# A change to a kernel

A Trainium2 kernel in Tile for eight cores. Each change is traced through the code before it is run; then its result is given, and at the end why.

## The inputs

From the reference program:

~~~python
kernel_name = 'mk_xattn_ffn_d1_seqx_r4_86066b'
~~~

The reference program's inputs, by name, type and shape, before any split over the cores:

~~~text
x: bfloat16 [4, 512, 512]
ctx_1024: bfloat16 [4, 512, 256]
L0_xattn_Wq: bfloat16 [128, 256]
L0_xattn_bq: bfloat16 [128]
L0_xattn_Wk: bfloat16 [128, 256]
L0_xattn_bk: bfloat16 [128]
L0_ffn_w1: bfloat16 [2048, 512]
L0_ffn_b1: bfloat16 [2048]
L0_ffn_w2: bfloat16 [512, 2048]
L0_ffn_b2: bfloat16 [512]
~~~

## The kernel

This version passes the check below.

~~~python
from concourse import bass, mybir
from concourse.libnrt import PhysicalAddress, get_dma_mask_from_physical, logical_to_physical_core_id
from concourse.masks import make_identity
ALL = ("core_a", "core_b", "hbm")
BF = mybir.dt.bfloat16
F32 = mybir.dt.float32
ALU = mybir.AluOpType
ACTF = mybir.ActivationFunctionType
AX = mybir.AxisListType
ENG = mybir.EngineType
EPS = 1e-5
def input_shard_spec():
    return {
        "x": (("core_a", "core_b"), "hbm", None),
        "ctx_1024": (("core_a", "core_b"), None, None),
        "L0_ffn_w1": (ALL, None),
        "L0_ffn_w2": (None, ALL),
    }
def peer_phys(arm, rank):
    return logical_to_physical_core_id(arm.logical - arm.logical % 8 + rank, arm.node_id_4, trn_type="TRN2")
def route(arm, rank):
    phys = peer_phys(arm, rank)
    pa = PhysicalAddress.from_phys(phys, node_id=arm.node_id_4)
    return dict(pid=pa.pnc, routing_id=pa.rid, dma_engine_mask=get_dma_mask_from_physical(int(arm) % 128, phys))
def kernel(tc, ins, outs):
    nc = tc.nc
    G = [list(range(8))]
    x, ctx = ins["x"], ins["ctx_1024"]
    wq, wk = ins["L0_xattn_Wq"], ins["L0_xattn_Wk"]
    bq = ins["L0_xattn_bq"]
    w1, w2, b1, b2 = ins["L0_ffn_w1"], ins["L0_ffn_w2"], ins["L0_ffn_b1"], ins["L0_ffn_b2"]
    out = outs[0].rearrange("b s d -> (b s) d").rearrange("(r t p) d -> t p r d", t=2, p=128)
    V, A, P, T = nc.vector, nc.scalar, nc.gpsimd, nc.tensor
    CH = [(0, 0, 256), (0, 256, 512), (1, 0, 256), (1, 256, 512)]
    PARTS = [(0, 0, 128), (1, 0, 128), (2, 0, 32), (2, 32, 80), (2, 80, 128)]
    PARTS += [(3, 0, 32), (3, 32, 80), (3, 80, 128)]
    with tc.sbuf_pool(name="sb", bufs=1) as sb, tc.psum_pool(name="ps", bufs=1) as psp, tc.manual_schedule():
        def bank(i, dt=F32):
            return psp.tile([128, 512 if dt == F32 else 1024], dt, name=f"bank{i}", tag=f"bank{i}")
        def S(shape, dt, name):
            return sb.tile(shape, dt, name=name)
        c_sb, wqk = S([128, 4, 256], BF, "c_sb"), S([128, 2, 256], BF, "wqk")
        w1_sb, w2_sb, x_sb = S([128, 2, 512], BF, "w1_sb"), S([128, 4, 256], BF, "w2_sb"), S([128, 2, 512], BF, "x_sb")
        brow, bqs, b2_sb = S([16, 128], BF, "brow"), S([128, 1], BF, "bqs"), S([128, 512], BF, "b2_sb")
        zw = S([128, 128], BF, "zw")
        ident, nident = S([128, 128], BF, "ident"), S([128, 128], BF, "nident")
        scl = S([128, 128], F32, "scl")
        half = S([128, 2], F32, "half")
        tiny = S([128, 2], F32, "tiny")
        asum = [S([128, w + 1], F32, f"asum{w}") for w in range(2)]
        asall = [S([128, 8, w + 1], F32, f"asall{w}") for w in range(2)]
        W1h = [S([128, 8, 256], BF, f"W1h_{i}") for i in range(2)]
        W1 = [None, S([128, 8, 512], BF, "W1_1")]
        W2 = [S([128, 8, 512], BF, f"W2_{j}") for j in range(2)]
        rT = [S([128, 4, 128], BF, f"rT{m}") for m in range(2)]
        yo = S([128, 512], BF, "yo")
        ys = [S([128, 8, b - a], BF, f"ys{i}") for i, (t, a, b) in enumerate(CH)]
        cv = ctx[0].rearrange("(t p) c -> p t c", p=128)
        A.dma_start(out=c_sb[:, 2:4, :], in_=cv[:, 2:4, :])
        nc.sync.dma_start(out=c_sb[:, 0:2, :], in_=cv[:, 0:2, :])
        nc.sync.dma_start(out=wqk[:, 0, :], in_=wq[:, :])
        nc.sync.dma_start(out=wqk[:, 1, :], in_=wk[:, :])
        xv = x[0].rearrange("(t p) d -> p t d", p=128)
        nc.sync.dma_start(out=x_sb[:, 0, :], in_=xv[:, 0, :])
        nc.sync.dma_start(out=w1_sb[:], in_=w1.rearrange("(j p) d -> p j d", p=128))
        nc.sync.dma_start(out=x_sb[:, 1, :], in_=xv[:, 1, :])
        nc.sync.dma_start(out=w2_sb[:], in_=w2.rearrange("(o p) f -> p o f", p=128))
        V.memset(zw[:], 0.0)
        V.memset(tiny[:], 0.0)
        make_identity(nc, ident[:])
        P.dma_start(out=bqs[:], in_=bq.rearrange("(p o) -> p o", o=1))
        nel = 2048 * 512
        P.dma_start(out=brow[:], in_=b1.rearrange("(t p) -> t p", p=128))
        V.memset(scl[:], 0.5 / nel)
        V.memset(half[:], -0.5)
        V.tensor_scalar(out=nident[:], in0=ident[:], scalar1=-1.0, scalar2=None, op0=ALU.mult)
        A.activation(out=tiny[:, 1:2], in_=tiny[:, 0:1], func=ACTF.Exp)
        misc = bank(7)
        hp0 = bank(6)
        warm = hp0[:, 0:128]
        wkp, b1p = misc[:, 128:130], misc[:, 144:160]
        thp = [misc[:, 160:168], hp0[:, 256:272]]
        def heat(n):
            for _ in range(n):
                T.matmul(warm, lhsT=zw[:], rhs=zw[:], start=True, stop=True)
        def tr(dst, src):
            T.transpose(out=dst, in_=src, identity=ident[:])
        with tc.collective(
            replica_groups=G,
            shared_outs=[t[:] for t in (*asall, *W1h, W1[1], *W2, *rT, *ys)],
            sems=11 + len(PARTS),
        ) as cc:
            s = cc.sems
            pat = "R p f -> S p R f"
            heat(19)
            ct = S([128, 2, 512], BF, "ct")
            def ctrans(h):
                ctp = bank(4 * h, BF)
                ctv = ctp[:, 0:512].rearrange("p (c n) -> p c n", c=2)
                for c in range(2):
                    for t in range(2):
                        tr(ctv[:, c, t * 128 : (t + 1) * 128], c_sb[:, 2 * h + t, c * 128 : (c + 1) * 128])
                V.tensor_copy(out=ct[:, :, h * 256 : h * 256 + 256], in_=ctv)
            ctrans(0)
            ctrans(1)
            mp, up = [bank(1), bank(2)], [bank(3), None]
            msb = [S([128, 256], BF, f"msb{c}") for c in range(2)]
            for c in range(2):
                T.matmul(
                    mp[c][:, 0:256], lhsT=wqk[:, 0, c * 128 : (c + 1) * 128], rhs=wqk[:, 1, :], start=True, stop=True
                )
                A.copy(out=msb[c][:], in_=mp[c][:, 0:256])
            for c in range(2):
                T.matmul(
                    wkp[:, c : c + 1], lhsT=wqk[:, 1, c * 128 : (c + 1) * 128], rhs=bqs[:], start=True, stop=True
                )
            wkb = S([128, 2], F32, "wkb")
            V.tensor_copy(out=wkb[:], in_=wkp)
            heat(3)
            st = S([128, 2, 2, 6], F32, "st")
            mvx = S([128, 2, 2], F32, "mvx")
            V.bn_stats(out=st[:, 0, 0, :], in_=x_sb[:, 0, :])
            up[1] = bank(4)
            for arm in tc.SwitchCoreId([ENG.PE], n=128):
                h = arm.logical % 2
                for m in range(2):
                    for c in range(2):
                        for e_ in range(2):
                            T.matmul(
                                up[m][:, e_ * 128 : (e_ + 1) * 128], lhsT=msb[c][:, e_ * 128 : (e_ + 1) * 128],
                                rhs=ct[:, c, (2 * h + m) * 128 : (2 * h + m + 1) * 128], start=(c == 0 and e_ == 0), stop=(c == 1),
                                skip_group_check=True,
                            )
            junk = S([128, 1024], BF, "junk")
            def abs_sum(src, dst):
                A.activation(out=junk[:, 0 : src.shape[1]], in_=src, func=ACTF.Abs, accum_out=dst)
            def exchange_sums(w):
                cc.remote_dma_broadcast_einops(asall[w][:], asum[w][:], remote_sem=s[w], repeat=pat)
                cc.wait_inc(s[w], 16, acquire=[asall[w][:]])
            uT = S([128, 2, 2, 128], BF, "uT")
            for m in range(2):
                V.tensor_tensor(
                    out=uT[:, m], in0=up[m][:, 0:256].rearrange("p (e q) -> p e q", e=2),
                    in1=wkb[:].rearrange("p (e o) -> p e o", o=1).broadcast_to([128, 2, 128]), op=ALU.add,
                )
            V.bn_stats(out=st[:, 1, 0, :], in_=x_sb[:, 1, 0:256])
            w2v = w2_sb[:].rearrange("p o f -> p (o f)")
            abs_sum(w1_sb[:].rearrange("p j d -> p (j d)"), asum[0][:])
            exchange_sums(0)
            P.dma_start(out=b2_sb[:], in_=b2.rearrange("(o p) -> o p", o=1).broadcast_to([128, 512]))
            abs_sum(w2v[:, 0:512], asum[1][:, 0:1])
            e = [bank(0), bank(1)]
            for m in range(2):
                for c in range(2):
                    T.matmul(e[m][:], lhsT=uT[:, m, c, :], rhs=ct[:, c, :], start=(c == 0), stop=(c == 1))
            xtp = bank(5, BF)
            xT = S([128, 4, 256], BF, "xT")
            for n in range(4):
                for t in range(2):
                    tr(xtp[:, n * 256 + t * 128 : n * 256 + (t + 1) * 128], x_sb[:, t, n * 128 : (n + 1) * 128])
            nmax, ssum, rsum = S([128, 2], F32, "nmax"), S([128, 2], F32, "ssum"), S([128, 2], F32, "rsum")
            pe_ = [S([128, 512], BF, f"pe{m}") for m in range(2)]
            pn = [S([128, 512], BF, f"pn{m}") for m in range(2)]
            pT = [S([128, 4, 128], BF, f"pT{m}") for m in range(2)]
            for m in range(2):
                V.tensor_reduce(out=nmax[:, m : m + 1], in_=e[m][:], axis=AX.X, op=ALU.max, negate=True)
                A.activation(
                    out=pe_[m][:], in_=e[m][:], func=ACTF.Exp, bias=nmax[:, m : m + 1], scale=1.0,
                    accum_out=ssum[:, m : m + 1],
                )
            A.copy(out=xT[:].rearrange("p n l -> p (n l)"), in_=xtp[:])
            abs_sum(w2v[:, 512:1024], asum[1][:, 1:2])
            T.matmul(b1p, lhsT=brow[:], rhs=ident[0:16, 0:16], start=True, stop=True)
            b1T = S([128, 16], F32, "b1T")
            r2p = bank(4, BF)
            for j in range(2):
                for o in range(4):
                    tr(r2p[:, (j * 4 + o) * 128 : (j * 4 + o + 1) * 128], w2_sb[:, o, j * 128 : (j + 1) * 128])
            r2T = S([128, 1024], BF, "r2T")
            A.activation(out=tiny[:, 1:2], in_=scl[:, 0:1], func=ACTF.Sqrt)
            T.matmul(thp[0], lhsT=scl[:], rhs=asall[0][:].rearrange("p r c -> p (r c)"), start=True, stop=True)
            heat(9)
            th = [S([128, 1], F32, f"th{w}") for w in range(2)]
            trs = [S([128, 1], F32, f"trs{w}") for w in range(2)]
            def scale_p(m):
                V.tensor_scalar(out=pn[m][:], in0=pe_[m][:], scalar1=rsum[:, m : m + 1], scalar2=None, op0=ALU.mult)
            def ptrans(m):
                ptp = bank(2 + m, BF)
                for n in range(4):
                    tr(ptp[:, n * 128 : (n + 1) * 128], pn[m][:, n * 128 : (n + 1) * 128])
                V.tensor_copy(out=pT[m][:].rearrange("p n m -> p (n m)"), in_=ptp[:, 0:512])
            gl = [[[S([128, 512], BF, f"gl{w}{i}{j}") for j in range(2)] for i in range(2)] for w in range(2)]
            q = [[S([128, 512], BF, f"q{w}_{j}") for j in range(2)] for w in range(2)]
            raw = [w1_sb[:].rearrange("p j d -> p (j d)"), w2_sb[:].rearrange("p o f -> p (o f)")]
            def qgt(w, j):
                c = slice(j * 512, j * 512 + 512)
                V.tensor_scalar(out=gl[w][0][j][:], in0=raw[w][:, c], scalar1=th[w][:], scalar2=None, op0=ALU.is_gt)
            def qlt(w, j):
                c = slice(j * 512, j * 512 + 512)
                V.tensor_scalar(
                    out=gl[w][1][j][:], in0=raw[w][:, c], scalar1=-1.0, scalar2=th[w][:], op0=ALU.mult, op1=ALU.is_gt
                )
            def qtrans(w, j, b, ks=(0, 1, 2, 3)):
                qp = bank(b)
                for k in ks:
                    for i, idn in enumerate((ident, nident)):
                        T.matmul(
                            qp[:, k * 128 : (k + 1) * 128], lhsT=gl[w][i][j][:, k * 128 : (k + 1) * 128], rhs=idn[:],
                            start=(i == 0), stop=(i == 1),
                        )
                return qp
            def wsend(dst, src, sem):
                cc.remote_dma_broadcast_einops(dst[:], src[:], remote_sem=sem, repeat=pat)
                cc.wait_inc(sem, 16, acquire=[dst[:]])
            vx, rx, sx = S([128, 2], F32, "vx"), S([128, 2], F32, "rx"), S([128, 2], F32, "sx")
            ex, nb = S([128, 2], F32, "ex"), S([128, 2], F32, "nb")
            V.reciprocal(out=rsum[:, 0:1], in_=ssum[:, 0:1])
            scale_p(0)
            V.bn_stats(out=st[:, 1, 1, :], in_=x_sb[:, 1, 256:512])
            V.tensor_reduce(out=trs[0][:], in_=thp[0], axis=AX.X, op=ALU.add)
            V.reciprocal(out=rsum[:, 1:2], in_=ssum[:, 1:2])
            scale_p(1)
            ptrans(0)
            V.tensor_scalar(out=th[0][:], in0=trs[0][:], scalar1=0.5e-8, scalar2=None, op0=ALU.max)
            V.bn_aggr(out=mvx[:, 0, :], in_=st[:, 0, 0])
            V.bn_aggr(out=mvx[:, 1, :], in_=st[:, 1])
            heat(2)
            ptrans(1)
            V.tensor_scalar(out=vx[:], in0=mvx[:, :, 1], scalar1=EPS, scalar2=None, op0=ALU.add)
            P.tensor_tensor(out=rx[:], in0=vx[:], in1=half[:], op=ALU.pow)
            qgt(0, 0)
            qlt(0, 0)
            V.tensor_tensor(out=sx[:], in0=vx[:], in1=rx[:], op=ALU.mult)
            for arm in tc.SwitchCoreId([ENG.Pool]):
                me = arm.logical % 8
                for m in range(2):
                    cc.remote_dma(rT[m][:], pT[m][:], remote_sem=s[6 + m], local_sem=s[8], **route(arm, me ^ 1))
            for m in range(2):
                cc.wait_inc(s[6 + m], 16, acquire=[rT[m][:]])
            xs = [S([128, 512], BF, f"xs{t}") for t in range(2)]
            def scale_x(eng, t):
                eng.tensor_scalar(out=xs[t][:], in0=x_sb[:, t, :], scalar1=sx[:, t : t + 1], scalar2=None, op0=ALU.mult)
            scale_x(V, 0)
            exchange_sums(1)
            scale_x(P, 1)
            qgt(0, 1)
            qlt(0, 1)
            V.tensor_scalar(out=ex[:], in0=vx[:], scalar1=EPS, scalar2=None, op0=ALU.mult)
            def qsend1(i):
                qp = qtrans(0, 0, 5, (2 * i, 2 * i + 1))
                c = slice(i * 256, i * 256 + 256)
                A.copy(out=q[0][0][:, c], in_=qp[:, c])
                wsend(W1h[i], q[0][0][:, c], s[9 + i])
            z = [[bank(0), bank(2)], [bank(1), bank(3)]]
            stz = S([128, 2, 2, 6], F32, "stz")
            mvz, rz = S([128, 2, 2], F32, "mvz"), S([128, 2], F32, "rz")
            zc = [[S([128, 256], BF, f"zc{t}{m}") for m in range(2)] for t in range(2)]
            dz = [S([128, 128], BF, f"dz{t}") for t in range(2)]
            xnT = [S([128, 128], BF, f"xnT{k}") for k in range(2)]
            xn2 = [S([128, 2, 128], BF, f"xn2_{i}") for i in range(3)]
            def xk(t, k):
                return xnT[k][:] if 2 * t + k // 2 == 0 else xn2[2 * t + k // 2 - 1][:, k % 2, :]
            def mcols(ap, m):
                return ap.rearrange("p (h g c) -> p h g c", h=2, g=2)[:, :, m, :]
            def zv(t, m):
                return z[t][m][:, 0:256].rearrange("p (h c) -> p h c", h=2)
            def zmm(h, src, t, m, start, stop=False):
                for n in range(4):
                    T.matmul(
                        zv(t, m)[:, h], lhsT=xT[:, n, t * 128 : (t + 1) * 128], rhs=src[m][:, n, :],
                        start=(start and n == 0), stop=(stop and n == 3), skip_group_check=True,
                    )
            def zown(parts):
                for arm in tc.SwitchCoreId([ENG.PE], n=128):
                    for t, m in parts:
                        zmm(arm.logical % 2, pT, t, m, True)
            def zskip(t, m, stop=False):
                T.matmul(
                    zv(t, m), lhsT=ident[:], rhs=mcols(xs[t][:], m), start=False, stop=stop, skip_group_check=True
                )
            def zpeer(t, m):
                for arm in tc.SwitchCoreId([ENG.PE], n=128):
                    zmm(1 - arm.logical % 2, rT, t, m, False, True)
            def bnz(t, m):
                V.bn_stats(out=stz[:, t, m, :], in_=z[t][m][:, 0:256])
            def ln_head(t):
                V.bn_aggr(out=mvz[:, t, :], in_=stz[:, t])
                V.tensor_tensor(out=rz[:, t : t + 1], in0=mvz[:, t, 1:2], in1=ex[:, t : t + 1], op=ALU.add)
                V.reciprocal(out=rz[:, t : t + 1], in_=rz[:, t : t + 1])
            def center(t, m, on_dve=False):
                o = zc[t][m][:].rearrange("p (h c) -> p h c", h=2)
                if on_dve:
                    V.tensor_scalar(
                        out=o, in0=zv(t, m), scalar1=mvz[:, t, 0:1], scalar2=-1.0, op0=ALU.subtract, op1=ALU.mult
                    )
                else:
                    A.activation(out=o, in_=zv(t, m), func=ACTF.Identity, bias=mvz[:, t, 0:1], scale=-1.0)
            def ln_diag(t):
                A.activation(out=dz[t][:], in_=ident[:], func=ACTF.Sqrt, scale=rz[:, t : t + 1])
            def xmm(dst, t, k):
                T.matmul(
                    dst, lhsT=zc[t][k % 2][:, k // 2 * 128 : (k // 2 + 1) * 128], rhs=dz[t][:], start=True, stop=True
                )
            def xpair(t, i, b, copy):
                tp = bank(b)
                for k in (2 * i, 2 * i + 1):
                    xmm(tp[:, k % 2 * 128 : (k % 2 + 1) * 128], t, k)
                copy(out=xn2[2 * t + i - 1][:].rearrange("p k l -> p (k l)"), in_=tp[:, 0:256])
            zown(((0, 0), (1, 0), (0, 1)))
            qsend1(0)
            A.copy(out=r2T[:], in_=r2p[:])
            for arm in tc.SwitchCoreId([ENG.PE], n=128):
                zmm(1 - arm.logical % 2, rT, 0, 0, False)
                zskip(0, 0, True)
                zskip(0, 1)
                zmm(1 - arm.logical % 2, rT, 0, 1, False, True)
            bnz(0, 0)
            V.tensor_copy(out=b1T[:], in_=b1p)
            qsend1(1)
            bnz(0, 1)
            qp1 = qtrans(0, 1, 7)
            zskip(1, 0)
            zpeer(1, 0)
            zown(((1, 1),))
            zskip(1, 1)
            ln_head(0)
            center(0, 0)
            ln_diag(0)
            center(0, 1, True)
            bnz(1, 0)
            raw[1] = r2T[:]
            T.matmul(thp[1], lhsT=scl[:], rhs=asall[1][:].rearrange("p r c -> p (r c)"), start=True, stop=True)
            V.tensor_reduce(out=trs[1][:], in_=thp[1], axis=AX.X, op=ALU.add)
            V.tensor_scalar(out=th[1][:], in0=trs[1][:], scalar1=0.5e-8, scalar2=None, op0=ALU.max)
            V.tensor_tensor(out=nb[:], in0=mvx[:, :, 0], in1=rx[:], op=ALU.mult)
            A.copy(out=q[0][1][:], in_=qp1[:])
            wsend(W1[1], q[0][1], s[3])
            for k, copy in enumerate((A.copy, V.tensor_copy)):
                tp = bank(4 + k)
                xmm(tp[:, 0:128], 0, k)
                copy(out=xnT[k][:], in_=tp[:, 0:128])
            zpeer(1, 1)
            xpair(0, 1, 7, A.copy)
            bnz(1, 1)
            ln_head(1)
            center(1, 0)
            ln_diag(1)
            center(1, 1, True)
            A.activation(out=tiny[:, 1:2], in_=tiny[:, 0:1], func=ACTF.Gelu)
            hT = S([128, 2, 16, 128], BF, "hT")
            def w1t(j, r, k):
                if j == 0:
                    return W1h[k // 2][:, r, k % 2 * 128 : (k % 2 + 1) * 128]
                return W1[1][:, r, k * 128 : (k + 1) * 128]
            def mm1(t, j, gs, banks, split=False, between=None):
                hp = [hp0 if b == "hp0" else bank(b) for b in banks]
                for ks in ((0, 1), (2, 3)) if split else ((0, 1, 2, 3),):
                    for i, g in enumerate(gs):
                        for r in range(4):
                            if between is not None and ks == (2, 3) and i == 1 and r == 0:
                                between()
                            for k in ks:
                                T.matmul(
                                    hp[i][:, r * 128 : (r + 1) * 128], lhsT=w1t(j, g * 4 + r, k),
                                    rhs=xk(t, k), start=(k == 0 and (r == 0 or not split)), stop=(k == 3),
                                    skip_group_check=True,
                                )
                for i, g in enumerate(gs):
                    for q_ in range(4):
                        r = g * 4 + q_
                        A.activation(
                            out=hT[:, t, j * 8 + r, :], in_=hp[i][:, q_ * 128 : (q_ + 1) * 128], func=ACTF.Gelu,
                            bias=b1T[:, r * 2 + j : r * 2 + j + 1], scale=-1.0,
                        )
            def mm2(c, j):
                t, a, b = CH[c]
                for i in range(2) if c == 3 else (None,):
                    c0, c1 = ((a, a + 192), (a + 192, b))[i] if c == 3 else (a, b)
                    o = (y[3][i] if c == 3 else y[c])[:, 0 : c1 - c0]
                    for r in range(8):
                        T.matmul(
                            o, lhsT=hT[:, t, j * 8 + r, :], rhs=W2[j][:, r, c0:c1],
                            start=(j == 0 and r == 0), stop=(j == 1 and r == 7),
                        )
                    if c == 3 and j == 1:
                        V.tensor_add(out=yo[:, c0:c1], in0=o, in1=x1b[:, t, c0:c1])
            def addy(c):
                t, a, b = CH[c]
                V.tensor_add(out=yo[:, a:b] if t else ys[c][:, 0], in0=y[c][:, 0 : b - a], in1=x1b[:, t, a:b])
            def emit(parts):
                for arm in tc.SwitchCoreId([ENG.Pool, ENG.SP, ENG.Activation]):
                    me = arm.logical % 8
                    for i in parts:
                        c, p0, p1 = PARTS[i]
                        t, a, b = CH[c]
                        if me:
                            cc.remote_dma(ys[c][p0:p1, me], yo[p0:p1, a:b] if t else ys[c][p0:p1, 0], remote_sem=s[11 + i], **route(arm, 0))
                        else:
                            n = sum(
                                get_dma_mask_from_physical(peer_phys(arm, r), int(arm) % 128).bit_count()
                                for r in range(1, 8)
                            )
                            cc.wait_inc(s[11 + i], n, acquire=[ys[c][p0:p1, 1:8]])
                            nc.sync.dma_start(out=out[t][p0:p1, t:, a:b], in_=ys[c][p0:p1, t:])
                    if not me and t:
                        P.dma_start(out=out[1][:, 0, :], in_=yo[:])
            def qsend2(j):
                V.tensor_sub(out=q[1][j][:], in0=gl[1][0][j][:], in1=gl[1][1][j][:])
                wsend(W2[j], q[1][j], s[4 + j])
            def second_tile():
                qgt(1, 0)
                qlt(1, 0)
                xpair(1, 0, 4, V.tensor_copy)
                xpair(1, 1, 7, V.tensor_copy)
            mm1(0, 0, (0, 1), ("hp0", 5), split=True, between=second_tile)
            qsend2(0)
            qgt(1, 1)
            qlt(1, 1)
            qsend2(1)
            mm1(1, 0, (0,), (4,), split=True)
            mm1(1, 0, (1,), (7,))
            seen = [t[:] for t in (*asall, *rT, *W1h, W1[1], *W2)]
            cc.wait_inc(s[8], 32, acquire_for_writing=[pT[0][:], pT[1][:]], block_collective=True)
            x1b = S([128, 2, 512], F32, "x1b")
            b2m = S([128, 2, 512], F32, "b2m")
            for t in range(2):
                V.tensor_scalar(
                    out=b2m[:, t, :], in0=b2_sb[:], scalar1=nb[:, t : t + 1], scalar2=None, op0=ALU.subtract
                )
                for m in range(2):
                    V.scalar_tensor_tensor(
                        out=mcols(x1b[:, t, :], m), in0=zv(t, m), scalar=rx[:, t : t + 1],
                        in1=mcols(b2m[:, t, :], m), op0=ALU.mult, op1=ALU.add,
                    )
            mm1(0, 1, (0,), (6,))
            mm1(0, 1, (1,), (5,))
            y = [bank(0), bank(2)]
            mm1(1, 1, (0,), (4,))
            mm2(0, 0)
            mm2(1, 0)
            mm2(0, 1)
            addy(0)
            mm2(1, 1)
            addy(1)
            mm1(1, 1, (1,), (7,))
            nc.sync.keepalive_nop([nc.sync.lower_ap(t) for t in seen])
            emit((0, 1))
            y += [bank(1), (bank(3), bank(6))]
            mm2(2, 0)
            mm2(2, 1)
            addy(2)
            mm2(3, 0)
            mm2(3, 1)
            emit(range(2, len(PARTS)))
            nc.sync.keepalive_nop([nc.sync.lower_ap(ys[c][p0:p1, 1:8]) for c, p0, p1 in PARTS])
~~~

## The check

Each version is built for the chip and then run in the instruction-level simulator with its race detector on. The run must end, and the outputs must be finite and agree with the reference within bounds. A version can fail by a data race, a semaphore race, a deadlock, NaN or inf, wrong values, a read of memory that it has not written, or a refusal by the build. The simulator fills memory that was never written with NaN and refuses most reads of bytes that still belong to an earlier tile. Tile gives a tile its slot at its first write; tiles of one tag take their slots in the order in which the code first writes them, while other ready work may be reordered; a deadlock over slots is found when the kernel is built.

## Change 1, to the kernel above

~~~diff
--- before.py
+++ after.py
@@ -46,6 +46,7 @@
         ident, nident = S([128, 128], BF, "ident"), S([128, 128], BF, "nident")
         scl = S([128, 128], F32, "scl")
         half = S([128, 2], F32, "half")
+        ones, aw = S([128, 2], BF, "ones"), S([128, 512], BF, "aw")
         tiny = S([128, 2], F32, "tiny")
         asum = [S([128, w + 1], F32, f"asum{w}") for w in range(2)]
         asall = [S([128, 8, w + 1], F32, f"asall{w}") for w in range(2)]
@@ -73,12 +74,15 @@
         P.dma_start(out=brow[:], in_=b1.rearrange("(t p) -> t p", p=128))
         V.memset(scl[:], 0.5 / nel)
         V.memset(half[:], -0.5)
+        V.memset(ones[:, 0:1], -1.0)
+        V.memset(ones[:, 1:2], 2.0)
         V.tensor_scalar(out=nident[:], in0=ident[:], scalar1=-1.0, scalar2=None, op0=ALU.mult)
         A.activation(out=tiny[:, 1:2], in_=tiny[:, 0:1], func=ACTF.Exp)
         misc = bank(7)
         hp0 = bank(6)
         warm = hp0[:, 0:128]
         wkp, b1p = misc[:, 128:130], misc[:, 144:160]
+        abp = misc[:, 184:185]
         thp = [misc[:, 160:168], hp0[:, 256:272]]
         def heat(n):
             for _ in range(n):
@@ -149,6 +153,7 @@
             exchange_sums(0)
             P.dma_start(out=b2_sb[:], in_=b2.rearrange("(o p) -> o p", o=1).broadcast_to([128, 512]))
             abs_sum(w2v[:, 0:512], asum[1][:, 0:1])
+            P.tensor_scalar(out=aw[:], in0=w2v[:, 512:1024], scalar1=0.0, scalar2=None, op0=ALU.max)
             e = [bank(0), bank(1)]
             for m in range(2):
                 for c in range(2):
@@ -169,7 +174,8 @@
                     accum_out=ssum[:, m : m + 1],
                 )
             A.copy(out=xT[:].rearrange("p n l -> p (n l)"), in_=xtp[:])
-            abs_sum(w2v[:, 512:1024], asum[1][:, 1:2])
+            A.copy(out=asum[1][:, 1:2], in_=abp)
+            V.bn_stats(out=st[:, 1, 1, :], in_=x_sb[:, 1, 256:512])
             T.matmul(b1p, lhsT=brow[:], rhs=ident[0:16, 0:16], start=True, stop=True)
             b1T = S([128, 16], F32, "b1T")
             r2p = bank(4, BF)
@@ -179,7 +185,13 @@
             r2T = S([128, 1024], BF, "r2T")
             A.activation(out=tiny[:, 1:2], in_=scl[:, 0:1], func=ACTF.Sqrt)
             T.matmul(thp[0], lhsT=scl[:], rhs=asall[0][:].rearrange("p r c -> p (r c)"), start=True, stop=True)
-            heat(9)
+            heat(5)
+            for o in range(8):
+                T.matmul(
+                    abp, lhsT=aw[:, o * 128 - 512 : o * 128 - 384] if o >= 4 else w2v[:, 512 + o * 128 : 640 + o * 128],
+                    rhs=ones[:, o // 4 : o // 4 + 1], start=(o == 0), stop=(o == 7), skip_group_check=True,
+                )
+            heat(4)
             th = [S([128, 1], F32, f"th{w}") for w in range(2)]
             trs = [S([128, 1], F32, f"trs{w}") for w in range(2)]
             def scale_p(m):
@@ -215,19 +227,18 @@
             vx, rx, sx = S([128, 2], F32, "vx"), S([128, 2], F32, "rx"), S([128, 2], F32, "sx")
             ex, nb = S([128, 2], F32, "ex"), S([128, 2], F32, "nb")
             V.reciprocal(out=rsum[:, 0:1], in_=ssum[:, 0:1])
+            V.bn_aggr(out=mvx[:, 0, :], in_=st[:, 0, 0])
             scale_p(0)
-            V.bn_stats(out=st[:, 1, 1, :], in_=x_sb[:, 1, 256:512])
+            V.bn_aggr(out=mvx[:, 1, :], in_=st[:, 1])
+            V.reciprocal(out=rsum[:, 1:2], in_=ssum[:, 1:2])
+            V.tensor_scalar(out=vx[:], in0=mvx[:, :, 1], scalar1=EPS, scalar2=None, op0=ALU.add)
+            scale_p(1)
+            P.tensor_tensor(out=rx[:], in0=vx[:], in1=half[:], op=ALU.pow)
+            ptrans(0)
             V.tensor_reduce(out=trs[0][:], in_=thp[0], axis=AX.X, op=ALU.add)
-            V.reciprocal(out=rsum[:, 1:2], in_=ssum[:, 1:2])
-            scale_p(1)
-            ptrans(0)
+            heat(2)
             V.tensor_scalar(out=th[0][:], in0=trs[0][:], scalar1=0.5e-8, scalar2=None, op0=ALU.max)
-            V.bn_aggr(out=mvx[:, 0, :], in_=st[:, 0, 0])
-            V.bn_aggr(out=mvx[:, 1, :], in_=st[:, 1])
-            heat(2)
             ptrans(1)
-            V.tensor_scalar(out=vx[:], in0=mvx[:, :, 1], scalar1=EPS, scalar2=None, op0=ALU.add)
-            P.tensor_tensor(out=rx[:], in0=vx[:], in1=half[:], op=ALU.pow)
             qgt(0, 0)
             qlt(0, 0)
             V.tensor_tensor(out=sx[:], in0=vx[:], in1=rx[:], op=ALU.mult)
~~~

### Trace

1. The hunks, in order.
- Adds `ones` [128,2] bf16 and `aw` [128,512] bf16 in pool `sb`, about 1 KiB per partition.
- Adds two memsets, `ones[:, 0:1]` = -1.0 and `ones[:, 1:2]` = 2.0.
- Adds the view `abp = misc[:, 184:185]`, one fp32 column of the bank 7 tile.
- Adds a Pool `tensor_scalar` max with 0 from `w2v[:, 512:1024]` into `aw`.
- Replaces `abs_sum(w2v[:, 512:1024], asum[1][:, 1:2])` by `A.copy(out=asum[1][:, 1:2], in_=abp)`. `V.bn_stats` into `st[:, 1, 1, :]` moves up beside it.
- Splits `heat(9)` into 5 and 4, with eight matmuls into `abp` between.
- Reorders `bn_aggr`, `rsum`, `vx`, `rx`, `ptrans`, `heat(2)` and the `th[0]` chain. No semaphore changes.

2. New operands. `ones` and `aw` are SBUF tiles, first written by V and P respectively. The Pool op reads `w2v` and writes `aw`, both in SBUF, so it meets the rule that GpSimd cannot touch PSUM. `w2_sb` is filled by the sync DMA before its first use, and the passing code already has `abs_sum(w2v[:, 0:512], ...)` reading it earlier. The slot of `aw` is unshared (its own name, bufs=1). The matmuls take bf16 `lhsT` [128,128] and bf16 `rhs` [128,1] and write fp32 [128,1] in PSUM. These are legal shapes.

3. The arithmetic of the eight matmuls. For o=0 the `lhsT` is `w2v[:, 512:640]` with `ones[:, 0:1]` = -1. For o=3 it is `w2v[:, 896:1024]`. For o=4 it is `aw[:, 0:128]` with `ones[:, 1:2]` = 2, and for o=7 `aw[:, 384:512]`. The column sum is therefore the sum of 2·max(w,0) − w = |w|. Each `abp` row holds a sum over partitions for four columns rather than over a row's columns. The later `T.matmul(thp[1], lhsT=scl[:], ...)` sums over all partitions, so the total is the same. The method is sound.

4. Accumulation flags in bank 7. Could the o=0 `start=True` damage other groups in the bank? On trn2 it clears written-bits over the 2 KiB bank but not data, as the Trainium skill's PSUM page states. `wkp`, `b1p` and `thp[0]` are each single matmuls with start and stop, issued before it, so nothing is left to accumulate. Columns 128:130, 144:160, 160:168 and 184 are disjoint. Their data remain for `V.tensor_copy(out=b1T[:], in_=b1p)` and the `trs[0]` reduce. No harm there.

5. Who writes `abp` before it is read? The read is `A.copy(out=asum[1][:, 1:2], in_=abp)`, directly after `A.copy(out=xT...)`. The writes are in `for o in range(8): T.matmul(abp, ...)`, which the code reaches later: after the `b1p` matmul, the eight `r2p` transposes, the `Sqrt` activation, the `thp[0]` matmul and `heat(5)`.

6. Could Tile nevertheless order the copy after the matmuls? Dependences are taken from the access history as instructions are traced. When the copy is traced, the history of `misc` holds only the `wkp` matmuls (columns 128:130) and the `V.tensor_copy(out=wkb[:], in_=wkp)`. The eight matmuls come later and so are recorded as writers after a reader: the matmul waits for the copy, never the reverse. The block is also under `tc.manual_schedule()`, and the `A.copy` is a direct call, not a deferred closure such as `mm2`. Nothing places it later.

7. Were those bytes written by anything else earlier? `misc` is the first tile tagged `bank7`. Writes to it before the copy are the two `wkp` matmuls, each one column at 128 or 129. `heat` writes `warm = hp0[:, 0:128]` in bank 6. `ctrans` uses banks 0 and 4, `mp` banks 1 and 2, `up` banks 3 and 4, `e` banks 0 and 1, `xtp` bank 5. The `b1p` and `thp[0]` matmuls come after the copy and touch columns 144:160 and 160:168. Column 184 on all 128 partitions is therefore never written before the copy reads it, and the simulator's NaN fill stands there.

8. Would the build stop it first? The tile `misc` already has its slot through the `wkp` write, so the read is of a placed tile. The access is fp32 from PSUM by ScalarE into SBUF, which is allowed. No cycle arises either: the copy needs only work traced before it, and the `abp` matmuls wait on the copy, which waits on nothing of theirs.

9. What follows the read, if it were tolerated? `asum[1][:, 1:2]` would hold the fill, `exchange_sums(1)` would broadcast it into `asall[1]`, and the `thp[1]` matmul would spread it to every row of `thp[1]`. The eight `abp` matmuls would produce a right sum that no instruction reads.

10. The moved statistics. `V.bn_stats(out=st[:, 1, 1, :], ...)` now precedes both `bn_aggr` calls; `st[:, 0, 0]` and `st[:, 1, 0]` were written earlier. `mvx` is written by both before `vx` reads it, and `vx` before the Pool pow into `rx`. `half` is set by the memset. `sx` still follows `rx`.

11. The softmax and threshold moves. `rsum[:, 0:1]` precedes `scale_p(0)`, `rsum[:, 1:2]` precedes `scale_p(1)`, and both precede `ptrans(0)` and `ptrans(1)`. `trs[0]` precedes `th[0]`, which precedes `qgt(0, 0)`. `nb` still follows `mvx` and `rx`. Each read keeps its producer ahead.

12. Weighing. One fault is found: the read of `abp` occurs ahead of every write of it, on every schedule and every core. NaN further on is only its consequence, since the offending read itself comes first. The forecast is that the simulator stops at, or reports, the Activation copy reading unwritten PSUM in column 184 of bank 7; a report as NaN is the less likely form of the same fault.

Verdict before the run: it reads memory that it has not written, or goes out of bounds (chance of passing: 3 in 100).

### Result

The version read memory that it had not written, or went out of bounds.

~~~text
concourse.bass_interp.WorkerFailure: Worker process crashed during simulation: 1 (exit code 1), 2 (exit code 1), 3 (exit code 1), 4 (exit code 1), 5 (exit code 1), 6 (exit code 1), 7 (exit code 1), 8 (exit code 1)
Worker 1 raised RuntimeError: Attempt to read data for psum tensor bank7_156 (id: 1) accessed memory that's uninitialized
(The other workers' errors are in this exception's `raised`, and on stderr.)
~~~

## Trying a fix

Steps 5 to 7 found it: the message's uninitialized `bank7_156` is `misc`, whose column 184, `abp`, the Activation copy reads before all eight matmuls. The repair needs that copy after `o == 7` and before `exchange_sums(1)`; directly behind the loop meets both, with the matmuls kept in place.

~~~diff
--- before.py
+++ after.py
@@ -175,5 +175,4 @@
                 )
             A.copy(out=xT[:].rearrange("p n l -> p (n l)"), in_=xtp[:])
-            A.copy(out=asum[1][:, 1:2], in_=abp)
             V.bn_stats(out=st[:, 1, 1, :], in_=x_sb[:, 1, 256:512])
             T.matmul(b1p, lhsT=brow[:], rhs=ident[0:16, 0:16], start=True, stop=True)
@@ -192,4 +191,5 @@
                     rhs=ones[:, o // 4 : o // 4 + 1], start=(o == 0), stop=(o == 7), skip_group_check=True,
                 )
+            A.copy(out=asum[1][:, 1:2], in_=abp)
             heat(4)
             th = [S([128, 1], F32, f"th{w}") for w in range(2)]
~~~

The copy now follows every writer of `abp`, so column 184 is written on all 128 partitions, and both columns of `asum[1]` are filled before the broadcast. Activation newly waits for the `thp[0]` matmul through PE order; that exchange needs only earlier Activation work, so no cycle arises. Bank 7 holds no open group at `o == 0`. A fault hidden in the new Pool op or the reordered statistics remains possible but unlikely. Chance of passing: 89 in 100.

The patched version passed the check.

The run confirms that the check passes once the copy stands behind the eight matmuls; the patched version was not run on a chip. The patch cures the fault and keeps every part of the change except the copy's early place. The copy now waits for the `abp` matmuls and, through PE order, for `thp[0]`. The next Activation instruction, the copy out of `qp` in `qsend1(0)`, needed both already: its matmuls follow the `abp` matmuls on PE and take `gl` values made with `th[0]`. No run tested the reordered statistics alone.

## Why change 1 failed

The rule comes from the code and the message: outside a run-time loop, and where Tile adds the waits between the accesses (so not within a `tile_critical` body), a reader sees, of its own core's writes, only those traced before it. Before the change, `abs_sum` computed this half straight from `w2v` in SBUF, so no PSUM writer had to precede it.

A chip would be harmed: the Trainium skill's PSUM page says data persists from earlier kernels, or reads 0.0 in a fresh process, so `asum[1]` would take a wrong value and the second threshold would be wrong (not run).

The trace in hindsight. The forecast was right. Steps 5 to 7 decided it: the copy's place in the code against the eight matmuls, the direction of the traced dependence, and the list of earlier writes to `misc`.

The result settles the doubt left open in step 12: the simulator refused the read as uninitialized, and no NaN was reported. The patched version runs the same eight-matmul absolute sum with its flags in bank 7 and passes, in agreement with steps 3 and 4.

To carry over. When a change replaces a direct computation by a PSUM partial sum and a copy out of it, find the writes of exactly those columns and confirm that all of them, from the first matmul of the sum to the last, stand above the copy in the traced code: with none above it the copy reads unwritten memory, and with only some, all with `skip_group_check=True` as here, it takes a partial sum; other columns of the same bank being written does not cover it.
